# A change to a kernel

A Trainium2 kernel in raw Bass. Each change is traced through the code before it is run; then its result is given, and at the end why.

## The inputs

From the reference program:

~~~python
kernel_name = 'mk_dlrm_tower_d1_rec_r8_a50d77'
~~~

The reference program's inputs, by name, type and shape:

~~~text
dense_ctx: float32 [2048, 16]
ids: int32 [2048, 32]
tbl_0: float32 [125000, 64]
tbl_1: float32 [12500, 64]
tbl_2: float32 [1250, 64]
tbl_3: float32 [12500, 64]
tbl_4: float32 [1000, 64]
tbl_5: float32 [125000, 64]
tbl_6: float32 [12500, 64]
tbl_7: float32 [1000, 64]
tbl_8: float32 [1000, 64]
tbl_9: float32 [1250, 64]
tbl_10: float32 [1250, 64]
tbl_11: float32 [125000, 64]
tbl_12: float32 [1250, 64]
tbl_13: float32 [12500, 64]
tbl_14: float32 [1000, 64]
tbl_15: float32 [1250, 64]
tbl_16: float32 [1000, 64]
tbl_17: float32 [12500, 64]
tbl_18: float32 [1250, 64]
tbl_19: float32 [12500, 64]
tbl_20: float32 [1000, 64]
tbl_21: float32 [12500, 64]
tbl_22: float32 [12500, 64]
tbl_23: float32 [1250, 64]
tbl_24: float32 [1000, 64]
tbl_25: float32 [1250, 64]
tbl_26: float32 [1000, 64]
tbl_27: float32 [1250, 64]
tbl_28: float32 [1000, 64]
tbl_29: float32 [1000, 64]
tbl_30: float32 [1000, 64]
tbl_31: float32 [1000, 64]
W_top1: float32 [512, 512]
b_top1: float32 [512]
W_top2: float32 [512, 256]
b_top2: float32 [256]
W_top3: float32 [256, 1]
L0_rec_W: float32 [496, 64, 64]
~~~

## The kernel

This version passes the check below. Parts that the changes do not touch are left out, as marked.

~~~python
from contextlib import ExitStack
import numpy as np
import concourse.bass as bass
from concourse import mybir
F32 = mybir.dt.float32
U32 = mybir.dt.uint32
ALU = mybir.AluOpType
ACT = mybir.ActivationFunctionType
AXIS = mybir.AxisListType
P = 128
BATCH = 2048
F = 32
D = 64
PAIRS = F // 2
BANK = 512
H1, H2 = 512, 256
WIDE = [128, 384, 512, 512, 512]
BLOCKS = len(WIDE)
FROM = [sum(WIDE[:t]) for t in range(BLOCKS)]
SUBS = [n // P for n in WIDE]
KEPT = 4
KEPT_COLS = KEPT * P
# ... lines 23 to 39 stand in the diff
for n in range(1, PAIRS):
    CHUNK_COL.append(col)
# ... lines 42 to 83 stand in the diff
        pool += 2.5 * SUBS[t]
        landed.append(pool + 2.5)
    def turn(where):
        nonlocal pe, act
        g = len(turned)
        turns.setdefault(where, []).append(g)
        pe = max(pe, landed[g]) + 0.25 + 0.46 * WIDE[g // PAIRS] / BANK
        act = max(act, pe) + 0.2 + WIDE[g // PAIRS] / 1200
        turned.append(pe)
        if g + 1 < BLOCKS * PAIRS:
            land(g + 1)
    def sum_up(where, most):
        nonlocal act
        while to_sum and (len(to_sum) > most or max(act, to_sum[0][2]) < pe):
            t, k, done = to_sum.pop(0)
            act = max(act, done + 0.1) + 0.245 * ACT_SEGS[t]
            acc_done.append(act)
            sums.setdefault(where, []).append((t, k))
    land(0)
# ... lines 103 to 113 stand in the diff
            pe += max(3.412 * WIDE[t - 1] / PARTS[t - 1] / BANK, 1.5) + 0.4
            act = max(act, pe) + 0.2 + WIDE[t - 1] / PARTS[t - 1] / 1200
        def may_turn():
            g = len(turned)
            if g >= BLOCKS * PAIRS:
                return False
# ... lines 120 to 161 stand in the diff
                sum_up((t, i), CSLOTS - 1)
                k = len(acc_done)
                if waiting == CSLOTS:
                    dve += waiting * reduce
                    waiting = 0
                if k:
                    dve = max(dve, acc_done[-1] if len(to_sum) == CSLOTS - 1 else 0)
# ... lines 169 to 178 stand in the diff
            dve += waiting * reduce
            waiting = 0
            if may_turn():
                turn((t, i, 2))
            if b == 0:
                sum_up((t, i), 0)
            pe += 1.706 * WIDE[t if b else max(t - 1, 0)] / BANK + 0.38
            if not crossed:
# ... lines 187 to 210 stand in the diff
                ident_in, sel_in, out):
    ctx = ExitStack()
    with ctx:
        def sb(name, cols, dt=F32):
            return ctx.enter_context(nc.sbuf_tensor(name, [P, cols], dt))
        def ps(name, cols):
            return ctx.enter_context(nc.psum_tensor(name, [P, cols], F32))
        def sem(name):
            return ctx.enter_context(nc.semaphore(name))
        w = sb("w", CHUNK_COL[-1])
        x = sb("x", PAIRS * BANK)
        kept = [sb(f"kept{v}", BANK // P * KEPT_COLS) for v in range(2)]
        raw = sb("raw", RAWS * BANK)
# ... lines 224 to 230 stand in the diff
        w3 = sb("w3", H2 // P)
        b1 = sb("b1", H1 // P)
        b2 = sb("b2", H2 // P)
        h1 = sb("h1", (H1 // P) * BANK)
        ident = sb("ident", P)
        sel = sb("sel", 62)
        idx = sb("idx", BATCH // P * F, U32)
        left = ps("left", RING * 2 * BANK)
        z_sum = ps("z_sum", BANK)
# ... lines 240 to 246 stand in the diff
        gathered = [sem(f"gathered{s}") for s in range(RAWS)]
        slot_free = sem("slot_free")
        x_turned = sem("x_turned")
        x_ready = sem("x_ready")
        mixed_in = sem("mixed_in")
        left_ready = sem("left_ready")
        prods_ready = sem("prods_ready")
        prods_summed = sem("prods_summed")
# ... lines 255 to 260 stand in the diff
        mlp_out = sem("mlp_out")
        mlp_taken = sem("mlp_taken")
        y_out = sem("y_out")
        low, high = slice(0, D), slice(D, P)
        def x_pair(t, k, rows=slice(0, P)):
            return x[rows, k * BANK:k * BANK + WIDE[t]]
        def left_bank(u, a, wide, rows=slice(0, P)):
            c = (u % RING * 2 + a) * BANK
            return left[rows, c:c + wide]
        def left_both(u, wide):
            c = u % RING * 2 * BANK
            return left[:, c:c + 2 * BANK].rearrange("p (a n) -> p a n", a=2)[:, :, 0:wide]
        def prods_both(q, wide):
            c = q % PSLOTS * 2 * BANK
            return prods[:, c:c + 2 * wide].rearrange("p (a n) -> p a n", a=2)
        def cprods_segs(k, first, last):
            c = k % CSLOTS * 2 * BANK
            return cprods[:, c + first * D:c + last * D]
        def cz_cols(t, k):
# ... lines 280 to 285 stand in the diff
        def raw_pair(r):
            return r // (PAIRS - KEPT) * PAIRS + KEPT + r % (PAIRS - KEPT)
        def rows_in(g):
# ... lines 289 to 294 stand in the diff
            v = t % 2 * BANK if c < 2 else 0
            return z[c][rows, v:v + WIDE[t]]
        def h2(t, j):
# ... lines 298 to 308 left out
        @block.sync
        def _(sp):
            early = SUBS[0] * F
# ... lines 312 to 318 stand in the diff
            def dense(t):
                if t >= 1:
                    sp.wait_ge(mlp_out, FIRST_LAYER[t - 1])
                sp.dma_start(z_chunk(t, 2, slice(DENSE_ROW, P)),
                             dense_t[:, FROM[t]:FROM[t] + WIDE[t]]).then_inc(dense_in, 16)
            def result(t):
                sp.wait_ge(mlp_taken, TOPS[t + 1])
                for s in range(SUBS[t]):
                    c = FROM[t] + s * P
                    sp.dma_start(out[:, c:c + P], h1[32 * s:32 * s + 1, 0:P]).then_inc(y_out, 16)
            sp.dma_start(idx[:, 0:early], ids[:, 0:early]).then_inc(idx_in[0], 16)
            for n in range(1, PAIRS):
                c = slice(CHUNK_COL[n - 1], CHUNK_COL[n])
                if n >= 4:
                    sp.wait_ge(x_turned, n - 3)
# ... lines 334 to 341 stand in the diff
                         w_top2.rearrange("(c p) n -> p c n", p=P)).then_inc(top_in, 16)
            sp.dma_start(w3[:, :], w_top3).then_inc(top_in, 16)
            sp.dma_start(b1[:, :], b_top1).then_inc(top_in, 16)
            sp.dma_start(b2[:, :], b_top2).then_inc(top_in, 16)
# ... lines 346 to 353 left out
            sp.wait_ge(y_out, 16 * (BATCH // P))
        @block.gpsimd
        def _(pool):
            for t in range(BLOCKS):
# ... lines 358 to 373 stand in the diff
                                c = r % RAWS * BANK + s * P + h * D
                                rows, landed = raw[:, c:c + D], gathered[r % RAWS]
                            pool.indirect_dma_start(
# ... lines 377 to 382 stand in the diff
            def side_free():
                nonlocal sides
                if sides:
                    what, count = SIDE[sides - 1]
                    if what == X:
# ... lines 388 to 405 stand in the diff
                        c = raw_number(g) % RAWS * BANK + s * P
# ... lines 407 to 417 stand in the diff
                if m is None:
                    pe.wait_ge(x_ready, t * PAIRS + 4 * n + 4)
                    nc.tensor.matmul(left_bank(u, 0, wide, low), w[low, c:c + D],
                                     x_pair(t, 4 * n, low), start=True, stop=True)
                    nc.tensor.matmul(left_bank(u, 0, wide, high), w[high, c + D:c + P],
                                     x_pair(t, 4 * n + 1, high), start=True, stop=True)
                    nc.tensor.matmul(left_bank(u, 1, wide, high), w[low, c + D:c + P],
                                     x_pair(t, 4 * n + 2, low), start=True, stop=True)
                    nc.tensor.matmul(left_bank(u, 1, wide, low), w[high, c:c + D],
                                     x_pair(t, 4 * n + 3, high), start=True, stop=True).then_inc(left_ready, 1)
                    return
                nc.tensor.matmul(left_bank(u, 0, wide), w[low, c:c + P], x_pair(t, m, low), start=True, stop=True)
                nc.tensor.matmul(left_bank(u, 1, wide), w[high, c:c + P], x_pair(t, m, high),
                                 start=True, stop=True).then_inc(left_ready, 1)
            def cross(t, k):
                (n, s), u = far_of(t, k), FAR_DONE[t][k] - 1
                c = CROSS_COL[n]
                if s == 0:
                    if t == 0:
                        pe.wait_ge(w_in[n - 1], 16)
                    pe.wait_ge(x_ready, t * PAIRS + n + 1)
                if u >= RING:
                    pe.wait_ge(prods_ready, u - RING + 1)
                cols = slice(n * BANK + s * P, n * BANK + (s + 1) * P)
# ... lines 442 to 451 stand in the diff
                    for v in range(SUBS[t]):
                        cols = slice(v * P, (v + 1) * P)
# ... lines 454 to 463 stand in the diff
                pe.wait_ge(act_summed, CSTART[t + 1])
                pe.wait_ge(dve_summed, CSTART[t + 1])
                for v in range(SUBS[t]):
# ... lines 467 to 478 stand in the diff
                        pe.wait_ge(dense_in, (t + 1) * 16)
                return nc.tensor.matmul(bank, w1[:, c * H1 + j * P:c * H1 + (j + 1) * P], part(t, h, z_chunk(t, c)),
                                        start=(c == Z_ORDER[0]), stop=(c == Z_ORDER[-1]))
# ... lines 482 to 485 left out
            def layer3(t):
                for c in range(H2 // P):
                    for s in range(SUBS[t]):
                        last = nc.tensor.matmul(side[32 * s:32 * s + 1, 0:P], w3[:, c:c + 1],
# ... lines 490 to 492 left out
            def top(t, o, h):
# ... lines 494 to 497 left out
                if o == MLPS - 1:
                    pe.wait_ge(mlp_taken, TOPS[t + 1] - 1)
                    last = layer3(t)
                else:
                    for k, c in enumerate(Z_ORDER):
                        last = layer1(t, o, c, bank, h) if o < H1 // P else layer2(t, o - H1 // P, k, bank, h)
                last.then_inc(mlp_out, 1)
            def finish(t):
                for j in range(H1 // P):
                    if j % 2 == 0:
                        pe.wait_ge(prods_ready, START[-1] - 2 + j // 2)
# ... lines 509 to 515 stand in the diff
                        last = layer1(t, j, c, tail_bank(j))
                        if c == Z_ORDER[-1]:
                            last.then_inc(mlp_out, 1)
                for j in range(H2 // P):
                    for c in range(H1 // P):
                        pe.wait_ge(mlp_taken, TOPS[t] + c + 1)
                        last = layer2(t, j, c, tail_bank(4 + j))
                    last.then_inc(mlp_out, 1)
                pe.wait_ge(mlp_taken, TOPS[t + 1] - 1)
                layer3(t).then_inc(mlp_out, 1)
            def serve(place):
                for o, h in PIECE_AT.get(place, []):
# ... lines 528 to 545 stand in the diff
                    for r in range(2 * b - 2, 2 * b):
# ... lines 547 to 553 stand in the diff
        def _(act):
            def take_x(g):
                t, n = divmod(g, PAIRS)
                act.wait_ge(x_turned, g + 1)
                if t >= 1:
                    act.wait_ge(prods_ready, USED[t - 1][n])
                nc.scalar.copy(x_pair(t, n), side[:, 0:WIDE[t]]).then_inc(x_ready, 1)
            def sum_cross(t, k):
                n, s = far_of(t, k)
# ... lines 563 to 569 stand in the diff
                for e in range(ACT_SEGS[t]):
                    c = cz_cols(t, k)[e]
                    one = cprods_segs(CSTART[t] + k, e, e + 1)
# ... lines 573 to 579 stand in the diff
                    act.wait_ge(mlp_out, FIRST_LAYER[t - 1])
                rows = slice(0, P if c < 2 else DENSE_ROW)
                nc.scalar.copy(z_chunk(t, c, rows), z_sum[rows, 0:WIDE[t]]).then_inc(z_ready, 1)
            def take_fourth(t):
                act.wait_ge(fourth_turned, t + 1)
# ... lines 585 to 590 stand in the diff
                    if o == 0 and h == 0 and t >= 1:
                        act.wait_ge(y_out, FROM[t] // P * 16)
                    nc.scalar.activation(part(t, h, h1[:, o * BANK:o * BANK + WIDE[t]]), bank, ACT.Relu,
# ... lines 594 to 598 left out
                else:
                    nc.scalar.copy(y(t), bank).then_inc(mlp_taken, 1)
            def serve(place):
                for o, h in PIECE_AT.get(place, []):
# ... lines 603 to 609 stand in the diff
                    sum_cross(t, k)
            act.dma_start(ident[:, :], ident_in).then_inc(consts_in, 16)
            act.dma_start(sel[:, :], sel_in).then_inc(consts_in, 16)
            for t in range(BLOCKS):
# ... lines 614 to 629 stand in the diff
            take_fourth(t)
            take_z(t, SUMMED - 1)
            for j in range(H1 // P):
                take_mlp(t, j, 0, tail_bank(j))
            for j in range(H2 // P):
                take_mlp(t, H1 // P + j, 0, tail_bank(4 + j))
            take_mlp(t, MLPS - 1, 0, made(t, MLPS - 1))
# ... lines 637 to 644 stand in the diff
                if m is None:
# ... lines 646 to 652 stand in the diff
            def cross(t, k):
                (n, s), u, q = far_of(t, k), FAR_DONE[t][k] - 1, CSTART[t] + k
                if q >= CSLOTS:
                    dve.wait_ge(act_summed, q - CSLOTS + 1)
                    dve.wait_ge(dve_summed, q - CSLOTS + 1)
                dve.wait_ge(left_ready, u + 1)
                by = kept[t % 2][:, s * KEPT_COLS:(s + 1) * KEPT_COLS]
                nc.vector.tensor_tensor(cprods_segs(q, 0, SEGS).rearrange("p (a n) -> p a n", a=2),
# ... lines 661 to 672 stand in the diff
                cols, e = cz_cols(t, k), ACT_SEGS[t]
                while e < SEGS:
                    more = next(m for m in range(SEGS - e, 0, -1) if cols[e + m - 1] - cols[e] == m - 1)
                    last = nc.vector.tensor_reduce(
                        cz[:, cols[e]:cols[e] + more],
                        cprods_segs(CSTART[t] + k, e, e + more).rearrange("p (a n) -> p a n", n=D),
                        AXIS.X, ALU.add)
                    e += more
                last.then_inc(dve_summed, 1)
# ... lines 682 to 696 stand in the diff
                sum_cross(*later.pop(0))
# ... lines 698 to 704 stand in the diff
    from concourse.bass_utils import run_bass_kernel_spmd
    w = inputs["L0_rec_W"]
    w_in = inputs["W_top1"]
    w_pairs = np.zeros((P, CHUNK_COL[-1]), w.dtype)
# ... lines 709 to 761 left out
~~~

## The check

Each version is built for the chip and then run in the instruction-level simulator with its race detector on. The run must end, and the outputs must be finite and agree with the reference within bounds. A version can fail by a data race, a semaphore race, a deadlock, NaN or inf, wrong values, a read of memory that it has not written, or a refusal by the build. The simulator fills memory that was never written with NaN and refuses most reads of bytes that still belong to an earlier tile.

## Change 1, to the kernel above

~~~diff
--- before.py
+++ after.py
@@ -23,17 +23,33 @@
 SEGS = 2 * 2 * KEPT
 ACT_SEGS = [12, 12, 12, 12, 12]
 CROSSES = [(PAIRS - KEPT) * s for s in SUBS]
-NEAR, GROUP = [], []
+LAST = BLOCKS - 1
+HELD = PAIRS - KEPT
+MIRRORS = [(m, s) for m in range(KEPT, HELD) for s in range(SUBS[LAST])]
+NEAR, GROUP, late = [], [], []
 for n in range(1, PAIRS):
-    more = [(m, n) for m in (range(n) if n < KEPT else range(KEPT, n))]
-    if n == PAIRS - 1 or n % 4 == 1 and n > 1:
-        more.append((None, 3 if n == PAIRS - 1 else n // 4 - 1))
+    more = [(m, n) for m in (range(n) if n < KEPT else range(KEPT, min(n, HELD)))]
+    if n == HELD - 1:
+        more, late = more[:3], more[3:]
+    if n > HELD:
+        late += [(m, n) for m in range(HELD, n)]
+    if n == HELD + 1:
+        late.append((None, 2))
+    if n % 4 == 1 and 1 < n < HELD:
+        more.append((None, n // 4 - 1))
     NEAR += more
     GROUP += [n] * len(more)
-NEARS = len(NEAR)
-OWN_AT = [NEAR.index((None, g)) for g in range(4)]
-STEPS = [NEARS + c for c in CROSSES]
+LATE = len(NEAR)
+NEAR += late + [(None, 3)]
+GROUP += [PAIRS - 1] * (len(NEAR) - LATE)
+MIRRORED = LATE - 32
+assert all(NEAR[MIRRORED + 8 * k + m - KEPT] == (m, HELD + k) for k in range(4) for m in range(KEPT, HELD))
+NEAR_OF = [[p for p in range(len(NEAR)) if t < LAST or not MIRRORED <= p < LATE] for t in range(BLOCKS)]
+NEARS = [len(steps) for steps in NEAR_OF]
+OWN_AT = [[steps.index(NEAR.index((None, g))) for g in range(4)] for steps in NEAR_OF]
+STEPS = [NEARS[t] + CROSSES[t] + (len(MIRRORS) if t == LAST else 0) for t in range(BLOCKS)]
 START = [sum(STEPS[:t]) for t in range(BLOCKS + 1)]
+NSTART = [sum(NEARS[:t]) for t in range(BLOCKS + 1)]
 CSTART = [sum(CROSSES[:t]) for t in range(BLOCKS + 1)]
 CROSS_COL, NEAR_COL, CHUNK_COL = {}, [], []
 col = 0
@@ -42,42 +58,54 @@
     if n >= KEPT:
         CROSS_COL[n] = col
         col += KEPT_COLS
-    for p in range(NEARS):
+    for p in range(LATE):
         if GROUP[p] == n:
             NEAR_COL.append(col)
             col += P
 CHUNK_COL.append(col)
+for p in range(LATE, len(NEAR)):
+    NEAR_COL.append(col)
+    col += P
+CHUNK_COL.append(col)
+HELD_STEP = CHUNK_COL[HELD] - CHUNK_COL[HELD - 1]
+assert all(NEAR_COL[p + 8] - NEAR_COL[p] == HELD_STEP for p in range(MIRRORED, LATE - 8))
 RING = 3
 PSLOTS = 8
 CSLOTS = 3
 RAWS = 4
-ROUNDS = NEARS // 2
+MSLOTS = 4
+MIRROR_FROM = 34
 BURST = 4
-BURSTS = NEARS // BURST
-CHUNK_ROUNDS = [16, 16, 6]
-SUMMED = len(CHUNK_ROUNDS)
+ROUNDS = [n // 2 for n in NEARS]
+RSTART = [sum(ROUNDS[:t]) for t in range(BLOCKS + 1)]
+BURSTS = [n // BURST for n in NEARS]
+SUMMED = 3
 CHUNKS = SUMMED + 1
-CHUNK_END = [sum(CHUNK_ROUNDS[:c + 1]) for c in range(SUMMED)]
+def row_of(p):
+    return p // 2 // 16, p // 2 % 16
+CHUNK_END = [[sum(row_of(steps[2 * r])[0] <= c for r in range(ROUNDS[t])) for c in range(SUMMED)]
+             for t, steps in enumerate(NEAR_OF)]
+SUMMED_DONE = [[t * SUMMED + c + 1 - (t == LAST and c > 0) for c in range(SUMMED)] for t in range(BLOCKS)]
 DENSE = 16
 DENSE_ROW = P - DENSE
-CROSS_ROWS = [r for r in range(DENSE_ROW) if r % 32 >= 2 * CHUNK_ROUNDS[-1]]
+CROSS_ROWS = [r for r in range(DENSE_ROW) if r % 32 >= 2 * (row_of(len(NEAR) - 1)[1] + 1)]
 Z_ORDER = [0, 1, 3, 2]
 MLPS = H1 // P + H2 // P + 1
 PARTS = [2 if WIDE[t] == BANK and t < BLOCKS - 1 else 1 for t in range(BLOCKS)]
 PIECES = [[(o, h) for o in range(MLPS) for h in range(1 if o == MLPS - 1 else PARTS[t])] for t in range(BLOCKS)]
 TOPS = [sum(len(PIECES[v]) for v in range(t)) for t in range(BLOCKS + 1)]
 FIRST_LAYER = [TOPS[t] + H1 // P * PARTS[t] for t in range(BLOCKS)]
-def chunk_of(r):
-    c = next(c for c in range(SUMMED) if r < CHUNK_END[c])
-    return c, r - (CHUNK_END[c] - CHUNK_ROUNDS[c])
 def schedule():
     order, turns, pieces, cross, sums, waiting = [], {}, {}, {}, {}, 0
     pool, pe, dve, act = 4.0, 0.0, 0.0, 0.0
-    turned, landed, left_done, acc_done, to_sum = [], [], [], [], []
+    turned, landed, left_done, acc_done, to_sum, folded = [], [], [], [], [], []
+    crossed_at = [0] * BLOCKS
     def land(g):
         nonlocal pool
         t, n = divmod(g, PAIRS)
-        if n >= KEPT:
+        if t == LAST and n == HELD:
+            pool = max(pool, crossed_at[t - 1])
+        elif n >= KEPT and (t < LAST or n < HELD):
             r = t * (PAIRS - KEPT) + n - KEPT - RAWS
             if r >= 0:
                 pool = max(pool, turned[r // (PAIRS - KEPT) * PAIRS + KEPT + r % (PAIRS - KEPT)])
@@ -103,11 +131,15 @@
     for t in range(BLOCKS):
         here = []
         order.append(here)
-        near, far, todo = 0, 0, list(PIECES[t - 1]) if t else []
+        near, far, mirror, todo = 0, 0, 0, list(PIECES[t - 1]) if t else []
         crossed = t == 0
-        spread = (BURSTS - 1) / len(todo) if len(todo) > H1 // P + MLPS else 0
+        spread = (BURSTS[t] - 1) / len(todo) if len(todo) > H1 // P + MLPS else 0
         last, since = {}, -9
         reduce = (64 * (SEGS - ACT_SEGS[t]) + 150) / 960
+        last_near = {}
+        for j, p in enumerate(NEAR_OF[t]):
+            for n in range(4 * NEAR[p][1], 4 * NEAR[p][1] + 4) if NEAR[p][0] is None else NEAR[p]:
+                last_near[n] = j
         def make(where):
             nonlocal pe, act
             pieces.setdefault(where, []).append(todo.pop(0))
@@ -120,42 +152,63 @@
             if g // PAIRS == t:
                 return pe > landed[g] + 1
             n = g % PAIRS
-            free = near > OWN_AT[0] if n < KEPT else near == NEARS or near > NEAR.index((n, PAIRS - 1)) \
-                if n < PAIRS - 1 else False
+            free = near > last_near[n]
             return g // PAIRS == t + 1 and free and (n < KEPT or far >= (n - KEPT + 1) * SUBS[t]) \
                 and len(here) > last.get(n, 0) + 3 and pe > landed[g] + 1
         for i in range(STEPS[t]):
             ready = len(turned) - t * PAIRS
-            can_near = near < NEARS and ready > GROUP[near]
+            p = NEAR_OF[t][near] if near < NEARS[t] else None
+            can_near = p is not None and ready > GROUP[p]
             can_far = far < CROSSES[t] and ready > KEPT + far // SUBS[t]
-            due = far * (NEARS - 7) < (near - 7) * CROSSES[t]
-            while not (can_near or can_far) or not can_near and near < NEARS \
+            if t < LAST:
+                due, can_mirror = far * (NEARS[t] - 7) < (near - 7) * CROSSES[t], False
+            else:
+                due = far * MIRROR_FROM < i * 19 if i < MIRROR_FROM else \
+                    (far - 19) * (STEPS[t] - MIRROR_FROM - 8) < (i - MIRROR_FROM) * (CROSSES[t] - 19)
+                can_mirror = mirror < len(MIRRORS) and len(turned) > t * PAIRS + HELD and \
+                    len(landed) == BLOCKS * PAIRS and pe > landed[-1] + 1 and \
+                    mirror * (STEPS[t] - 8 - MIRROR_FROM) < (i - MIRROR_FROM) * len(MIRRORS)
+            while not (can_near or can_far or can_mirror) or not can_near and near < NEARS[t] \
                     and (near < 7 or pe > landed[len(turned)] + 1):
                 while todo and crossed and pe + 1.5 < landed[len(turned)]:
                     make((t, i, 0))
                 turn((t, i, 0))
                 ready += 1
-                can_near = near < NEARS and ready > GROUP[near]
+                can_near = near < NEARS[t] and ready > GROUP[NEAR_OF[t][near]]
                 can_far = far < CROSSES[t] and ready > KEPT + far // SUBS[t]
             since += 1
             sum_up((t, i), CSLOTS)
-            if since == 5 and crossed and todo and near // BURST > spread * (len(PIECES[t - 1]) - len(todo)):
+            done = len(PIECES[t - 1]) - len(todo)
+            if t < LAST and since == 5 and crossed and todo and near // BURST > spread * done:
                 make((t, i, 1))
+            if t == LAST and since == 2 and may_turn():
+                turn((t, i, 1))
+            elif t == LAST and since > 2 and crossed and todo and                     (i - MIRROR_FROM // 2) * len(PIECES[t - 1]) > done * (STEPS[t] - MIRROR_FROM // 2 - 6):
+                make((t, i, 1))
+                since = 0
             u = len(left_done)
             if u >= RING:
                 pe = max(pe, left_done[u - RING])
-            if can_near and not (can_far and due):
+            if can_near and not (can_far and due) and not can_mirror:
                 here.append(near)
-                if NEAR[near][0] is None:
-                    for n in range(4 * NEAR[near][1], 4 * NEAR[near][1] + 4):
-                        last[n] = i
-                else:
-                    last[NEAR[near][0]] = last[NEAR[near][1]] = i
+                m, n = NEAR[p]
+                for k in range(4 * n, 4 * n + 4) if m is None else (m, n):
+                    last[k] = i
                 near += 1
                 pe += 0.853 * WIDE[t] / BANK
                 dve = max(dve, pe + 0.2) + (2 * WIDE[t] + 150) / 960
+            elif can_mirror and not (can_far and due):
+                here.append(NEARS[t] + CROSSES[t] + mirror)
+                pe += 0.853
+                if mirror >= MSLOTS:
+                    dve = max(dve, folded[(mirror - MSLOTS) // 2])
+                dve = max(dve, pe + 0.2) + 1.22
+                if mirror % 2:
+                    folded.append(max(dve, folded[-1] if folded else 0) + 6.6)
+                left_done.append(dve)
+                mirror += 1
             else:
-                here.append(NEARS + far)
+                here.append(NEARS[t] + far)
                 last[KEPT + far // SUBS[t]] = i
                 far += 1
                 pe += 0.853
@@ -169,10 +222,13 @@
                 dve = max(dve, pe + 0.2) + 1.22
                 to_sum.append((t, far - 1, dve))
                 left_done.append(dve)
+                crossed_at[t] = dve
                 waiting += 1
-            if here[-1] < NEARS:
+            if here[-1] < NEARS[t]:
                 left_done.append(dve)
-            if here[-1] >= NEARS or near % BURST:
+            if t == LAST and i == STEPS[t] - 3:
+                cross[t, i, 3] = True
+            if here[-1] >= NEARS[t] or near % BURST:
                 continue
             b = near // BURST - 1
             since = 0
@@ -187,24 +243,30 @@
                 cross[t, i, 3] = True
                 crossed = True
                 pe += 0.7
-        assert not todo, (t, todo)
+        assert not todo
     sum_up((BLOCKS, 0), 0)
     return order, turns, pieces, cross, sums
 ORDER, TURN_AT, PIECE_AT, CROSS_AT, SUM_AT = schedule()
-NEAR_DONE = [[START[t] + ORDER[t].index(p) + 1 for p in range(NEARS)] for t in range(BLOCKS)]
-FAR_DONE = [[START[t] + ORDER[t].index(NEARS + k) + 1 for k in range(CROSSES[t])] for t in range(BLOCKS)]
-USED = [[max([NEAR_DONE[t][p] for p in range(NEARS)
-              if NEAR[p][0] is None and NEAR[p][1] == n // 4 or NEAR[p][0] is not None and n in NEAR[p]]
+NEAR_DONE = [[START[t] + ORDER[t].index(j) + 1 for j in range(NEARS[t])] for t in range(BLOCKS)]
+FAR_DONE = [[START[t] + ORDER[t].index(NEARS[t] + k) + 1 for k in range(CROSSES[t])] for t in range(BLOCKS)]
+MIRROR_DONE = [START[LAST] + ORDER[LAST].index(NEARS[LAST] + CROSSES[LAST] + k) + 1 for k in range(len(MIRRORS))]
+USED = [[max([NEAR_DONE[t][j] for j, (m, k) in enumerate(NEAR[p] for p in NEAR_OF[t])
+              if m is None and k == n // 4 or m is not None and n in (m, k)]
              + [FAR_DONE[t][k] for k in range(CROSSES[t]) if KEPT + k // SUBS[t] == n])
-         for n in range(PAIRS)] for t in range(BLOCKS)]
+         for n in range(PAIRS)] for t in range(LAST)]
 PLACES = [(t, i, w) for t in range(BLOCKS) for i in range(STEPS[t]) for w in range(4)]
-X, MLP, FOURTH = range(3)
+X, MLP, FOURTH, SECOND = range(4)
 SIDE = []
+SECOND_AT = (LAST, STEPS[LAST] - 3, 3)
 for place in PLACES:
     SIDE += [(MLP, TOPS[place[0] - 1] + PIECES[place[0] - 1].index(piece) + 1) for piece in PIECE_AT.get(place, [])]
     SIDE += [(X, g + 1) for g in TURN_AT.get(place, [])]
-    SIDE += [(FOURTH, place[0])] if place in CROSS_AT else []
+    if place in CROSS_AT:
+        SIDE.append((SECOND, 1) if place == SECOND_AT else (FOURTH, place[0]))
 SIDE.append((FOURTH, BLOCKS))
+def mirror_row(m, a):
+    p = MIRRORED + m - KEPT
+    return 32 * (2 * (p % 2) + a) + 2 * row_of(p)[1]
 def far_of(t, k):
     return KEPT + k // SUBS[t], k % SUBS[t]
 def dlrm_kernel(nc, ids, tables, w_pairs, dense_t, w_top1, b_top1, w_top2, b_top2, w_top3,
@@ -224,7 +286,7 @@
         mixed = sb("mixed", 2 * BANK)
         prods = sb("prods", PSLOTS * 2 * BANK)
         cprods = sb("cprods", CSLOTS * 2 * BANK)
-        cz = sb("cz", 2 * BANK)
+        cz = sb("cz", 3 * BANK)
         z = [sb(f"z{c}", (2 if c < 2 else 1) * BANK) for c in range(CHUNKS)]
         w1 = sb("w1", CHUNKS * H1)
         w2 = sb("w2", (H1 // P) * H2)
@@ -240,7 +302,7 @@
         side = ps("side", BANK)
         idx_in = [sem(f"idx_in{v}") for v in range(2)]
         consts_in = sem("consts_in")
-        w_in = [sem(f"w_in{n}") for n in range(1, PAIRS)]
+        w_in = [sem(f"w_in{n}") for n in range(1, PAIRS + 1)]
         top_in = sem("top_in")
         dense_in = sem("dense_in")
         kept_in = [[sem(f"kept_in{v}{n}") for n in range(KEPT)] for v in range(2)]
@@ -255,6 +317,10 @@
         cz_clear = sem("cz_clear")
         act_summed = sem("act_summed")
         dve_summed = sem("dve_summed")
+        folded = sem("folded")
+        mirror_summed = sem("mirror_summed")
+        second_turned = sem("second_turned")
+        second_ready = sem("second_ready")
         fourth_turned = sem("fourth_turned")
         fourth_ready = sem("fourth_ready")
         z_ready = sem("z_ready")
@@ -280,6 +346,13 @@
             n, s = far_of(t, k)
             return [s * P + r for r in CROSS_ROWS[SEGS * (n - KEPT):SEGS * (n - KEPT + 1)]] if n < 8 else \
                 [BANK + s * P + SEGS * (n - 8) + e for e in range(SEGS)]
+        def held_rows(s):
+            return kept[1 - LAST % 2][:, s * KEPT_COLS:(s + 1) * KEPT_COLS]
+        def mprods(k):
+            c = k % 2 * 2 * BANK
+            return (raw if k % MSLOTS < 2 else x)[:, c:c + 2 * BANK]
+        def mprods_of_two(k):
+            return (raw if k % MSLOTS < 2 else x)[:, 0:4 * BANK]
         def raw_number(g):
             t, n = divmod(g, PAIRS)
             return t * (PAIRS - KEPT) + n - KEPT
@@ -289,6 +362,8 @@
             t, n = divmod(g, PAIRS)
             if n < KEPT:
                 return sum(2 * SUBS[v] * 16 for v in range(t % 2, t + 1, 2))
+            if t == LAST and n >= HELD:
+                return sum(2 * SUBS[v] * 16 for v in range(1 - t % 2, t, 2)) + 2 * SUBS[t] * 16
             r = raw_number(g)
             return sum(2 * SUBS[k // (PAIRS - KEPT)] * 16 for k in range(r % RAWS, r + 1, RAWS))
         def z_chunk(t, c, rows=slice(0, P)):
@@ -312,7 +387,8 @@
             def mix(t, g):
                 sp.wait_ge(x_ready, t * PAIRS + 4 * g + 4)
                 if t or g:
-                    sp.wait_ge(prods_ready, NEAR_DONE[t if g else t - 1][OWN_AT[g - 1]])
+                    v = t if g else t - 1
+                    sp.wait_ge(prods_ready, NEAR_DONE[v][OWN_AT[v][g - 1]])
                 for rows, a, k, of in ((low, 0, 0, high), (high, 0, 1, low), (high, 1, 2, high), (low, 1, 3, low)):
                     sp.dma_start(mixed[rows, a * BANK:a * BANK + WIDE[t]],
                                  x_pair(t, 4 * g + k, of)).then_inc(mixed_in, 16)
@@ -334,8 +410,11 @@
                 sp.dma_start(w[:, c], w_pairs[:, c]).then_inc(w_in[n - 1], 16)
                 if n == 4:
                     sp.dma_start(idx[:, early:], ids[:, early:]).then_inc(idx_in[1], 16)
-                if n in (8, 11, 15):
-                    mix(0, (8, 11, 15).index(n))
+                if n in (8, 11):
+                    mix(0, (8, 11).index(n))
+            c = slice(CHUNK_COL[-2], CHUNK_COL[-1])
+            sp.dma_start(w[:, c], w_pairs[:, c]).then_inc(w_in[PAIRS - 1], 16)
+            mix(0, 2)
             sp.dma_start(w1[:, :].rearrange("p (c n) -> p c n", c=CHUNKS),
                          w_top1.rearrange("(c p) n -> p c n", p=P)).then_inc(top_in, 16)
             sp.dma_start(w2[:, :].rearrange("p (c n) -> p c n", c=H1 // P),
@@ -358,16 +437,22 @@
                 if t < 2:
                     pool.wait_ge(idx_in[t], 16)
                 for n in range(PAIRS):
-                    r = raw_number(t * PAIRS + n)
+                    r, held = raw_number(t * PAIRS + n), t == LAST and n >= HELD
                     if n == 0 and t >= 2:
                         pool.wait_ge(prods_ready, FAR_DONE[t - 2][-1])
+                    elif held:
+                        if n == HELD:
+                            pool.wait_ge(prods_ready, FAR_DONE[t - 1][-1])
                     elif n >= KEPT and r >= RAWS:
                         pool.wait_ge(x_turned, raw_pair(r - RAWS) + 1)
                     pool.sem_inc(slot_free, 1)
                     for h in range(2):
                         for s in range(SUBS[t]):
                             i = (FROM[t] // P + s) * F + 2 * n + h
-                            if n < KEPT:
+                            if held:
+                                c = (n - HELD) * P + h * D
+                                rows, landed = held_rows(s)[:, c:c + D], kept_in[1 - t % 2][n - HELD]
+                            elif n < KEPT:
                                 c = s * KEPT_COLS + n * P + h * D
                                 rows, landed = kept[t % 2][:, c:c + D], kept_in[t % 2][n]
                             else:
@@ -377,6 +462,25 @@
                                 rows, None, tables[2 * n + h],
                                 bass.IndirectOffsetOnAxis(ap=idx[:, i:i + 1], axis=0),
                             ).then_inc(landed, 16)
+            folds = 0
+            for k in range(0, len(MIRRORS), 2):
+                m, s = MIRRORS[k]
+                pool.wait_ge(prods_ready, MIRROR_DONE[k + 1])
+                v = mprods_of_two(k).rearrange("p (e n) -> p e n", n=D)
+                n = D // 2
+                while n > 1:
+                    nc.gpsimd.tensor_tensor(v[:, :, 0:n], v[:, :, 0:n], v[:, :, n:2 * n], ALU.add).then_inc(folded, 1)
+                    folds += 1
+                    pool.wait_ge(folded, folds)
+                    n //= 2
+                for a in range(2):
+                    half = mprods_of_two(k).rearrange("p (s n) -> p s n", s=2)[:, :, a * BANK:(a + 1) * BANK]
+                    half = half.rearrange("p s (k h n) -> p s k h n", k=4, h=2)
+                    q, c = divmod(mirror_row(m, a), 32)
+                    to = cz[:, 2 * BANK + s * P:2 * BANK + (s + 2) * P].rearrange("p (s q k c) -> p s q k c", s=2, q=4, k=4)
+                    last = nc.gpsimd.tensor_tensor(to[:, :, q, :, c:c + 2], half[:, :, :, :, 0], half[:, :, :, :, 1],
+                                                   ALU.add)
+                last.then_inc(mirror_summed, 1)
         @block.tensor
         def _(pe):
             sides = 0
@@ -388,18 +492,25 @@
                         pe.wait_ge(x_ready, count)
                     elif what == MLP:
                         pe.wait_ge(mlp_taken, count)
+                    elif what == SECOND:
+                        pe.wait_ge(second_ready, count)
                     else:
                         pe.wait_ge(fourth_ready, count)
                 sides += 1
             def turn(g):
                 t, n = divmod(g, PAIRS)
-                if n < KEPT:
+                held = t == LAST and n >= HELD
+                if held:
+                    pe.wait_ge(kept_in[1 - t % 2][n - HELD], rows_in(g))
+                elif n < KEPT:
                     pe.wait_ge(kept_in[t % 2][n], rows_in(g))
                 else:
                     pe.wait_ge(gathered[raw_number(g) % RAWS], rows_in(g))
                 side_free()
                 for s in range(SUBS[t]):
-                    if n < KEPT:
+                    if held:
+                        rows = held_rows(s)[:, (n - HELD) * P:(n - HELD + 1) * P]
+                    elif n < KEPT:
                         c = s * KEPT_COLS + n * P
                         rows = kept[t % 2][:, c:c + P]
                     else:
@@ -407,11 +518,12 @@
                         rows = raw[:, c:c + P]
                     last = nc.tensor.transpose(side[:, s * P:(s + 1) * P], rows, ident[:, :])
                 last.then_inc(x_turned, 1)
-            def near(t, p):
-                (m, n), c, wide, u = NEAR[p], NEAR_COL[p], WIDE[t], NEAR_DONE[t][p] - 1
-                if p == 0 or GROUP[p] > GROUP[p - 1]:
+            def near(t, j):
+                p = NEAR_OF[t][j]
+                (m, n), c, wide, u = NEAR[p], NEAR_COL[p], WIDE[t], NEAR_DONE[t][j] - 1
+                if p == 0 or GROUP[p] > GROUP[p - 1] or p == LATE:
                     if t == 0:
-                        pe.wait_ge(w_in[GROUP[p] - 1], 16)
+                        pe.wait_ge(w_in[GROUP[p] - 1 if p < LATE else PAIRS - 1], 16)
                     pe.wait_ge(x_ready, t * PAIRS + GROUP[p])
                 if u >= RING:
                     pe.wait_ge(prods_ready, u - RING + 1)
@@ -442,10 +554,23 @@
                 nc.tensor.matmul(left_bank(u, 0, BANK), x[low, cols], w[low, c:c + KEPT_COLS], start=True, stop=True)
                 nc.tensor.matmul(left_bank(u, 1, BANK), x[high, cols], w[high, c:c + KEPT_COLS],
                                  start=True, stop=True).then_inc(left_ready, 1)
+            def mirror(t, k):
+                (m, s), u = MIRRORS[k], MIRROR_DONE[k] - 1
+                c = CHUNK_COL[HELD - 1]
+                pe.wait_ge(x_ready, t * PAIRS + m + 1)
+                pe.wait_ge(prods_ready, u - RING + 1)
+                cols = slice(m * BANK + s * P, m * BANK + (s + 1) * P)
+                weights = w[:, c:c + 4 * HELD_STEP].rearrange("p (k n) -> p k n", k=4)
+                c = NEAR_COL[MIRRORED + m - KEPT] - c
+                for a, half in ((0, low), (1, high)):
+                    last = nc.tensor.matmul(left_bank(u, a, BANK).rearrange("p (k n) -> p k n", k=4), x[half, cols],
+                                            weights[half, :, c:c + P], start=True, stop=True)
+                last.then_inc(left_ready, 1)
             def reduce(t, r):
-                c, s = chunk_of(r)
-                if s == 0 and t * SUMMED + c >= 1:
-                    pe.wait_ge(z_ready, t * SUMMED + c)
+                steps = NEAR_OF[t][2 * r:2 * r + 2]
+                c, s = row_of(steps[0])
+                if s == 0 and SUMMED_DONE[t][c] > 1:
+                    pe.wait_ge(z_ready, SUMMED_DONE[t][c] - 1)
                 if c == 2 and s == 0:
                     pe.wait_ge(act_summed, CSTART[t] + (8 - KEPT) * SUBS[t])
                     pe.wait_ge(dve_summed, CSTART[t] + (8 - KEPT) * SUBS[t])
@@ -454,10 +579,10 @@
                         nc.tensor.matmul(z_sum[:, cols], cz[:, cols], ident[:, :], start=(v == 0), stop=False)
                 pe.wait_ge(prods_ready, NEAR_DONE[t][2 * r + 1])
                 for g in range(4):
-                    moving = prods_both(t * NEARS + 2 * r + g // 2, WIDE[t])[:, g % 2, :]
+                    moving = prods_both(NSTART[t] + 2 * r + g // 2, WIDE[t])[:, g % 2, :]
                     last = nc.tensor.matmul(z_sum[32 * g:32 * g + 32, 0:WIDE[t]],
                                             sel[:, 30 - 2 * s:62 - 2 * s], moving,
-                                            start=(s == 0 and c < 2), stop=(s == CHUNK_ROUNDS[c] - 1))
+                                            start=(s == 0 and c < 2), stop=(r + 1 == CHUNK_END[t][c]))
                 last.then_inc(prods_summed, 1)
             def fourth(t):
                 side_free()
@@ -467,12 +592,21 @@
                     last = nc.tensor.transpose(side[:, v * P:(v + 1) * P],
                                                cz[:, BANK + v * P:BANK + (v + 1) * P], ident[:, :])
                 last.then_inc(fourth_turned, 1)
+            def second():
+                side_free()
+                pe.wait_ge(mirror_summed, len(MIRRORS) // 2)
+                for v in range(SUBS[LAST]):
+                    last = nc.tensor.transpose(side[:, v * P:(v + 1) * P],
+                                               cz[:, 2 * BANK + v * P:2 * BANK + (v + 1) * P], ident[:, :])
+                last.then_inc(second_turned, 1)
             def layer1(t, j, c, bank, h=0):
                 if j == 0 and h == 0:
                     if c == 0 and t == 0:
                         pe.wait_ge(top_in, 16 * 5)
-                    if c < SUMMED:
-                        pe.wait_ge(z_ready, t * SUMMED + c + 1)
+                    if t == LAST and c == 1:
+                        pe.wait_ge(second_ready, 1)
+                    elif c < SUMMED:
+                        pe.wait_ge(z_ready, SUMMED_DONE[t][c])
                     else:
                         pe.wait_ge(fourth_ready, t + 1)
                     if c == 2:
@@ -509,7 +643,7 @@
                     for c in Z_ORDER[:2]:
                         layer1(t, j, c, tail_bank(j))
                 fourth(t)
-                for r in range(ROUNDS - BURST // 2, ROUNDS):
+                for r in range(ROUNDS[t] - BURST // 2, ROUNDS[t]):
                     reduce(t, r)
                 for c in Z_ORDER[2:]:
                     for j in range(H1 // P):
@@ -528,18 +662,23 @@
                     top(place[0] - 1, o, h)
                 for g in TURN_AT.get(place, []):
                     turn(g)
-                if place in CROSS_AT:
+                if place == SECOND_AT:
+                    second()
+                elif place in CROSS_AT:
                     fourth(place[0] - 1)
             pe.wait_ge(consts_in, 32)
             for t in range(BLOCKS):
                 for i, k in enumerate(ORDER[t]):
                     for place in range(2):
                         serve((t, i, place))
-                    if k >= NEARS:
-                        cross(t, k - NEARS)
-                        continue
-                    near(t, k)
-                    if k % BURST != BURST - 1:
+                    if k >= NEARS[t] + CROSSES[t]:
+                        mirror(t, k - NEARS[t] - CROSSES[t])
+                    elif k >= NEARS[t]:
+                        cross(t, k - NEARS[t])
+                    else:
+                        near(t, k)
+                    if k >= NEARS[t] or k % BURST != BURST - 1:
+                        serve((t, i, 3))
                         continue
                     serve((t, i, 2))
                     b = k // BURST
@@ -547,7 +686,7 @@
                         if r >= 0:
                             reduce(t, r)
                         elif t >= 1:
-                            reduce(t - 1, r + ROUNDS)
+                            reduce(t - 1, r + ROUNDS[t - 1])
                     serve((t, i, 3))
             finish(BLOCKS - 1)
         @block.scalar
@@ -563,7 +702,7 @@
                 if t == 0 and k == 0:
                     act.wait_ge(cz_clear, 1)
                 if t >= 1 and s == 0 and n == KEPT:
-                    act.wait_ge(prods_summed, (t - 1) * ROUNDS + CHUNK_END[1] + 1)
+                    act.wait_ge(prods_summed, RSTART[t - 1] + CHUNK_END[t - 1][1] + 1)
                 if t >= 1 and s == 0 and n == 8:
                     act.wait_ge(fourth_turned, t)
                 act.wait_ge(prods_ready, FAR_DONE[t][k])
@@ -573,7 +712,7 @@
                     last = nc.scalar.activation(one, one, ACT.Copy, accum_out=cz[:, c:c + 1])
                 last.then_inc(act_summed, 1)
             def take_z(t, c):
-                act.wait_ge(prods_summed, t * ROUNDS + CHUNK_END[c])
+                act.wait_ge(prods_summed, RSTART[t] + CHUNK_END[t][c])
                 if c < 2 and t >= 2:
                     act.wait_ge(mlp_out, TOPS[t - 1])
                 if c == 2 and t >= 1:
@@ -585,6 +724,10 @@
                 if t >= 1:
                     act.wait_ge(mlp_out, FIRST_LAYER[t - 1])
                 nc.scalar.copy(z_chunk(t, CHUNKS - 1), side[:, 0:WIDE[t]]).then_inc(fourth_ready, 1)
+            def take_second():
+                act.wait_ge(second_turned, 1)
+                act.wait_ge(mlp_out, TOPS[LAST - 1])
+                nc.scalar.copy(z_chunk(LAST, 1), side[:, 0:WIDE[LAST]]).then_inc(second_ready, 1)
             def take_mlp(t, o, h, bank):
                 act.wait_ge(mlp_out, TOPS[t] + PIECES[t].index((o, h)) + 1)
                 if o < H1 // P:
@@ -603,7 +746,9 @@
                     take_mlp(place[0] - 1, o, h, made(place[0] - 1, o))
                 for g in TURN_AT.get(place, []):
                     take_x(g)
-                if place in CROSS_AT:
+                if place == SECOND_AT:
+                    take_second()
+                elif place in CROSS_AT:
                     take_fourth(place[0] - 1)
             def sum_up(where):
                 for t, k in SUM_AT.get(where, []):
@@ -614,16 +759,17 @@
                 for i, k in enumerate(ORDER[t]):
                     for place in range(2):
                         serve((t, i, place))
-                    if k >= NEARS or k % BURST != BURST - 1:
+                    if k >= NEARS[t] or k % BURST != BURST - 1:
                         sum_up((t, i))
+                        serve((t, i, 3))
                         continue
                     b = k // BURST
                     serve((t, i, 2))
                     sum_up((t, i))
                     if b == 0 and t >= 1:
                         take_z(t - 1, SUMMED - 1)
-                    elif 2 * b in CHUNK_END:
-                        take_z(t, CHUNK_END.index(2 * b))
+                    elif 2 * b in CHUNK_END[t][:2]:
+                        take_z(t, CHUNK_END[t].index(2 * b))
                     serve((t, i, 3))
             t = BLOCKS - 1
             sum_up((BLOCKS, 0))
@@ -637,8 +783,9 @@
         @block.vector
         def _(dve):
             later = []
-            def near(t, p):
-                (m, n), wide, u, q = NEAR[p], WIDE[t], NEAR_DONE[t][p] - 1, t * NEARS + p
+            def near(t, j):
+                p = NEAR_OF[t][j]
+                (m, n), wide, u, q = NEAR[p], WIDE[t], NEAR_DONE[t][j] - 1, NSTART[t] + j
                 if q >= PSLOTS:
                     dve.wait_ge(prods_summed, (q - PSLOTS) // 2 + 1)
                 dve.wait_ge(left_ready, u + 1)
@@ -646,7 +793,7 @@
                     dve.wait_ge(mixed_in, (t * 4 + n + 1) * 4 * 16)
                     by = mixed[:, :].rearrange("p (a n) -> p a n", a=2)[:, :, 0:wide]
                 else:
-                    if p == 0 or GROUP[p] > GROUP[p - 1]:
+                    if p == 0 or GROUP[p] > GROUP[p - 1] or p >= LATE:
                         dve.wait_ge(x_ready, t * PAIRS + n + 1)
                     by = x_pair(t, n).rearrange("p (a n) -> p a n", a=1).to_broadcast([P, 2, wide])
                 nc.vector.tensor_tensor(prods_both(q, wide), left_both(u, wide), by, ALU.mult).then_inc(prods_ready, 1)
@@ -661,12 +808,24 @@
                                         left_both(u, BANK),
                                         by.rearrange("p (a n) -> p a n", a=1).to_broadcast([P, 2, BANK]),
                                         ALU.mult).then_inc(prods_ready, 1)
+            def mirror(t, k):
+                (m, s), u = MIRRORS[k], MIRROR_DONE[k] - 1
+                if k == 0:
+                    for n in range(HELD, PAIRS):
+                        dve.wait_ge(kept_in[1 - t % 2][n - HELD], rows_in(t * PAIRS + n))
+                    dve.wait_ge(x_turned, t * PAIRS + HELD)
+                if k >= MSLOTS:
+                    dve.wait_ge(mirror_summed, (k - MSLOTS) // 2 + 1)
+                dve.wait_ge(left_ready, u + 1)
+                nc.vector.tensor_tensor(mprods(k).rearrange("p (a n) -> p a n", a=2), left_both(u, BANK),
+                                        held_rows(s).rearrange("p (a n) -> p a n", a=1).to_broadcast([P, 2, BANK]),
+                                        ALU.mult).then_inc(prods_ready, 1)
             def sum_cross(t, k):
                 n, s = far_of(t, k)
                 if t == 0 and k == 0:
                     dve.wait_ge(cz_clear, 1)
                 if t >= 1 and s == 0 and n == KEPT:
-                    dve.wait_ge(prods_summed, (t - 1) * ROUNDS + CHUNK_END[1] + 1)
+                    dve.wait_ge(prods_summed, RSTART[t - 1] + CHUNK_END[t - 1][1] + 1)
                 if t >= 1 and s == 0 and n == 8:
                     dve.wait_ge(fourth_turned, t)
                 dve.wait_ge(prods_ready, FAR_DONE[t][k])
@@ -682,15 +841,17 @@
             nc.vector.memset(cz[:, 0:BANK], 0.0).then_inc(cz_clear, 1)
             for t in range(BLOCKS):
                 for k in ORDER[t]:
-                    if k < NEARS:
+                    if k < NEARS[t]:
                         near(t, k)
+                    elif k >= NEARS[t] + CROSSES[t]:
+                        mirror(t, k - NEARS[t] - CROSSES[t])
                     else:
                         if len(later) == CSLOTS:
                             while later:
                                 sum_cross(*later.pop(0))
-                        cross(t, k - NEARS)
-                        later.append((t, k - NEARS))
-                    if k < NEARS and k % BURST == BURST - 1:
+                        cross(t, k - NEARS[t])
+                        later.append((t, k - NEARS[t]))
+                    if k < NEARS[t] and k % BURST == BURST - 1:
                         while later:
                             sum_cross(*later.pop(0))
             while later:
@@ -698,7 +859,7 @@
 def pair_number(i, j):
     return i * (F - 1) - i * (i - 1) // 2 + (j - i - 1)
 def z_row(p, a):
-    c, s = chunk_of(p // 2)
+    c, s = row_of(p)
     return c * P + 32 * (2 * (p % 2) + a) + 2 * s
 def kernel(**inputs):
     import concourse.bacc as bacc
~~~

### Trace

1. Hunks in order.
   - Constants: HELD=12, LAST=4. NEAR is reordered with a `late` tail. NEARS, ROUNDS, BURSTS, OWN_AT and CHUNK_END become per block. MIRRORS adds 32 steps to block 4.
   - w columns: the late steps form a 16th chunk, with `w_in[15]`.
   - schedule(): places mirror steps, extra turns and SECOND.
   - `cz` grows to 3 banks. New semaphores are folded, mirror_summed, second_turned and second_ready.
   - SP: loads the late chunk, then `mix(0, 2)`. Pool: held gathers go into kept[1], then the folds. PE: mirror and second, held turns, reduce by row_of. ACT: take_second, and place 3 is served at every step. DVE: mirror.

2. Counts. Groups 1 to 3 give 6 steps, 5 gives 2, 6 gives 2, 7 gives 3, 8 gives 4, 9 gives 6, 10 gives 6, and 11 gives 3 kept plus 4 late. That is 32. Groups 12 to 15 give 8 each, so LATE=64 and MIRRORED=32. The late tail is 4+2+2+3, plus (None,3), which is 12, so NEAR has 76 as before. Block 4 keeps 44 near steps, 22 rounds and 11 bursts. Steps 32..63 are exactly the rows of chunk 1. Both asserts hold: chunks 12..15 are 512+8*128=1536 columns each.

3. Does the tail of the kernel still meet the right left banks? `START[-1]-2+j//2` depends on the total. Before, it was 5*76+204=584. Now it is 4*76+44+204+32=584. The ring phase is unchanged even though tail_bank is not printed.

4. Block 4 reduction. CHUNK_END[4]=[16,16,22] and SUMMED_DONE[4]=[13,13,14]. Burst 8 on PE runs rounds 14 and 15, and ACT's `CHUNK_END[t].index(16)` gives 0, so take_z(4,0) makes z_ready 13. Round 16 (p=64, c=2, s=0) waits z_ready 13. Rounds 20 and 21 are left to finish, and take_z(4,2) gives 14. `stop` fires at r=15 and r=21. Each of these waits has its increment.

5. Weights. p==LATE waits `w_in[15]` in block 0. GROUP is 15, so PE has x pairs 0..14, and the late m values reach 14. DVE waits x_ready n+1 for each p>=LATE whose m is not None. SP issues the late chunk before `mix(0, 2)`, whose wait is on (None,1) in group 9. No cycle appears there.

6. Held gathers. kept[1] was last used by block 3. Pool waits prods_ready FAR_DONE[3][-1], after DVE's last reading cross. PE's block-3 transposes precede that through x_ready and left_ready. The count in rows_in is 96+128+128, which matches blocks 1 and 3 plus the held one. Could PE turn pair 12 of block 4 inside block 3 before the crosses end? may_turn wants near past (None,3), i.e. 76, and pairs 0..11 turned first. Pair 4 opens only at near 57, leaving about five bursts, so pair 12 is not reached.

7. Mirror destinations. k%4 in 0,1 writes raw[:,0:2048] and 2,3 writes x[:,0:2048]. Raw: `dve.wait_ge(x_turned, t * PAIRS + HELD)` is 76, and pairs 4..11 are the last raw users. x pairs 0..3 are read by near n<4 and by (None,0) at position 7. Mirrors need i>34 and at least 79 turned, when near is about 15. PE's reads precede left_ready, and SP's mix reads precede mixed_in, which DVE already waited on. Reuse: k=4 waits mirror_summed 1, k=6 waits 2. The pair freed each time is the right one.

8. Mirror mathematics. lhsT is x[half] (64x128) and rhs is weights [64,4,128], so the output is 128 samples by 512, one bank. Multiplying by held rows gives k*128+h*64+d. Folds run n=32,16,8,4,2, each followed by a wait on folded, leaving two elements; the last add joins them. The target row is 32q+8k+c+h: one k moves p by 8, s by 4 and the row by 8. Over m, a, k and h this covers 8*2*4*2=128 rows. Every column of the third cz bank is written before second reads it.

9. Pool operands. The final add has three free dims (s,k,h), strides 1024,128,64 in and 128,8,1 out. The Trainium skill gives the two-tensor layout as three 3-D patterns, so this fits. All operands are in SBUF. The a=0 add carries no increment, only a=1 does. Each Q7 core takes instructions in turn on its own partitions, and the skill makes completion wait for all eight cores, so a=1 complete implies a=0 complete.

10. Is SECOND placed after every mirror? STEPS[4]=124, so it stands at (4,121,3). Mirror k is permitted once k*82 < (i-34)*32, so k=31 is permitted from i=114. Far 47 is due at about 114 too. Mirror beats near, so the backlog clears by about 117. If turns come late (forced at near 32, i about 60), 64 steps remain for 32 mirrors, 20 crosses and 12 nears, and the catch-up still ends before 121. Others always remain, as at i=114 at most 83 of 92 could be done.

11. Side bank order. SIDE is built by place as pieces, turns, then SECOND or FOURTH, and PE and ACT serve in that order. ACT does sum_up before serve 3, so DVE crosses up to 121 get their act_summed. PE's second waits mirror_summed 16, which needs only steps already issued. take_second waits mlp_out TOPS[3], so z[1]'s old half, used by block 2, is free. layer1 with c=1 waits second_ready.

12. Are SP's result(3) and mix(4,g) ordered badly? Their loop is left out. Pieces of block 3 are paced to end near i=110, while (None,2) falls near 117, so no conflict is evident.

13. Space in bytes: w 63488, x 32768, kept 16384, raw 8192, mixed 4096, prods 32768, cprods 12288, cz 6144, z 12288, w1 8192, w2 4096, h1 8192, ident 512, sel 256, idx 2048, small ones 96. The total is 211808, against about 212,800. It fits with about 1,000 to spare.

14. Weighing: no fault found. The riskiest new access is DVE writing mirror products over raw and x while Pool folds them. It is closed by `dve.wait_ge(mirror_summed, (k - MSLOTS) // 2 + 1)` and the x_turned wait. Residual risk lies in the narrow space margin, the computed schedule and the unprinted host and SP lines. The forecast is a pass.

Verdict before the run: it passes the check (chance of passing: 80 in 100).

### Result

The version passed the check.

## Why change 1 passed

A near version failed with a data race:

~~~text
RaceCondition: Single-core race (core 0)
READ(raw) without proper synchronization with prior op WRITE(raw) which is Pool instruction #518, but this READ is only synchronized with Pool instructions through #4.
Prior Instruction I-1914 :  PL TensorTensor wait:S[prods_ready]>=485 out=[dt.float32@raw_set:[[2048, 128], [64, 16], [1, 32]]] in=[dt.float32@raw_set:[[2048, 128], [64, 16], [1, 32]], dt.float32@raw_set+32:[[2048, 128], [64, 16], [1, 32]]] op=AluOpType.add 
[cut]
~~~

From that version to this one (the hunks that bear on the fault; 5 others are left out):

~~~diff
--- before.py
+++ after.py
@@ -317,4 +318,5 @@
         act_summed = sem("act_summed")
         dve_summed = sem("dve_summed")
+        folded = sem("folded")
         mirror_summed = sem("mirror_summed")
         second_turned = sem("second_turned")
@@ -459,17 +463,22 @@
                                 bass.IndirectOffsetOnAxis(ap=idx[:, i:i + 1], axis=0),
                             ).then_inc(landed, 16)
-            for k, (m, s) in enumerate(MIRRORS):
-                pool.wait_ge(prods_ready, MIRROR_DONE[k])
-                v = mprods(k).rearrange("p (e n) -> p e n", n=D)
+            folds = 0
+            for k in range(0, len(MIRRORS), 2):
+                m, s = MIRRORS[k]
+                pool.wait_ge(prods_ready, MIRROR_DONE[k + 1])
+                v = mprods_of_two(k).rearrange("p (e n) -> p e n", n=D)
                 n = D // 2
                 while n > 1:
-                    nc.gpsimd.tensor_tensor(v[:, :, 0:n], v[:, :, 0:n], v[:, :, n:2 * n], ALU.add)
+                    nc.gpsimd.tensor_tensor(v[:, :, 0:n], v[:, :, 0:n], v[:, :, n:2 * n], ALU.add).then_inc(folded, 1)
+                    folds += 1
+                    pool.wait_ge(folded, folds)
                     n //= 2
                 for a in range(2):
-                    half = mprods(k)[:, a * BANK:(a + 1) * BANK].rearrange("p (k h n) -> p k h n", k=4, h=2)
+                    half = mprods_of_two(k).rearrange("p (s n) -> p s n", s=2)[:, :, a * BANK:(a + 1) * BANK]
+                    half = half.rearrange("p s (k h n) -> p s k h n", k=4, h=2)
                     q, c = divmod(mirror_row(m, a), 32)
-                    q = 2 * BANK + s * P + 32 * q
-                    to = cz[:, q:q + 32].rearrange("p (k q) -> p k q", k=4)[:, :, c:c + 2]
-                    last = nc.gpsimd.tensor_tensor(to, half[:, :, :, 0], half[:, :, :, 1], ALU.add)
+                    to = cz[:, 2 * BANK + s * P:2 * BANK + (s + 2) * P].rearrange("p (s q k c) -> p s q k c", s=2, q=4, k=4)
+                    last = nc.gpsimd.tensor_tensor(to[:, :, q, :, c:c + 2], half[:, :, :, :, 0], half[:, :, :, :, 1],
+                                                   ALU.add)
                 last.then_inc(mirror_summed, 1)
         @block.tensor
~~~

The place that could most easily have broken is the fold chain on Pool. Each fold after the n = 32 one reads, in place, sums that the previous Pool instruction wrote. The passing version puts `.then_inc(folded, 1)` on every fold and follows it with `pool.wait_ge(folded, folds)`. The counter gains 5 per pair of mirrors (n = 32, 16, 8, 4, 2), and the last wait also covers both final adds.

The near version had neither line. Its message names the writer: a Pool add over `raw` with 16 segments of 32 and offset +32, which is the n = 32 fold of one mirror. It was held only by `prods_ready>=485`. The reader is cut off. DVE starts the mirrors only after the last transposes out of `raw`, so the only later reads of `raw` are Pool's own, and the first of them is the next fold, n = 16. It was synchronized with Pool only through #4, while the writer is #518.

The deciding rule comes from the message: a read of bytes written by an earlier Pool instruction needs synchronization with it, and queue order was not accepted. The GPSIMD page likewise says that consecutive Pool instructions are no barrier between Q7 cores. All these operands start at partition 0. Whether the near version would give wrong sums on a chip is not run.

The pairing keeps reuse right: one `mirror_summed` per two mirrors, matched by `(k - MSLOTS) // 2 + 1`.

The trace in hindsight. Step 8 decided it, noting folds "each followed by a wait on folded", but it did not name this as the hazard. Step 14 ranked DVE reuse as riskiest instead.

False: step 3, "5*76+204=584" and "4*76+44+204+32=584". The crosses are 12*(1+3+4+4+4)=192, so both totals are 572; they are still equal, so the ring conclusion stands. Step 10, "at most 83 of 92": this holds only if 31 mirrors are already issued at i=114; with fewer, more of the 92 can be done.

Step 10 estimates the schedule, and step 12 rests on left-out lines. The pass settles, for the simulator, the order of `second`, that the buffers fit and the unincremented a=0 add.

To carry over. When a chain of in-place Pool operations is added, check that a wait on a semaphore that each one increments, or an explicit drain, stands on Pool before the next reads its output, and recount the consumers' waits if one increment now covers two items.
